# A change to a kernel

A Trainium2 kernel in Tile for eight cores. Each change is traced through the code before it is run; then its result is given, and at the end why.

## The inputs

From the reference program:

~~~python
kernel_name = 'mk_adaln_ffn_d1_seqx_r8_a5725b'
~~~

The reference program's inputs, by name, type and shape, before any split over the cores:

~~~text
x: bfloat16 [32, 128, 128]
cond_1024: bfloat16 [32, 128]
L0_cond_Wx: bfloat16 [128, 512]
L0_cond_Wh: bfloat16 [128, 512]
L0_cond_b: bfloat16 [512]
L0_ffn_norm_weight: bfloat16 [128]
L0_ffn_router_w: bfloat16 [8, 128]
L0_ffn_sw1: bfloat16 [128, 512]
L0_ffn_sb1: bfloat16 [512]
L0_ffn_sw2: bfloat16 [512, 128]
L0_ffn_sb2: bfloat16 [128]
L0_ffn_ew1: bfloat16 [8, 128, 512]
L0_ffn_eb1: bfloat16 [8, 512]
L0_ffn_ew2: bfloat16 [8, 512, 128]
L0_ffn_eb2: bfloat16 [8, 128]
~~~

## The kernel

This version passes the check below.

~~~python
import numpy as np
import concourse.bass as bass
from concourse import mybir
from concourse.masks import make_identity
from concourse.libnrt import PhysicalAddress, get_dma_mask_from_physical, logical_to_physical_core_id
ACT = mybir.ActivationFunctionType
ALU = mybir.AluOpType
F32, BF16, F16, I32 = mybir.dt.float32, mybir.dt.bfloat16, mybir.dt.float16, mybir.dt.int32
B, T = 4, 128
K = 8
HB = 4
TOL = 2.0 ** -9
E, H, D, C = 8, 512, 128, 4
BOTH_ACT = (1, 3, 6)
R2 = 32 + E + 1
WARM, SPIN, KEEP = 18, 44, 44
class Op:
    def __init__(self, prio, cost, emit, deps=(), take=(), give=(), after=0, order=()):
        (self.eng, self.cost), = cost.items()
        self.prio, self.emit, self.deps, self.order = prio, emit, list(deps), list(order)
        self.take, self.give, self.after = take, give, after
ORDER = (
    0, 1, 3, 54, 4, 55, 152, 5, 2, 57, 56, 6, 206, 153, 484, 154, 482, 489, 494, 58, 155, 493, 496, 208, 7, 59, 60,
    156, 8, 501, 485, 498, 157, 486, 61, 9, 10, 158, 207, 11, 62, 159, 12, 64, 13, 209, 161, 65, 509, 160, 14, 63,
    66, 513, 512, 162, 210, 67, 15, 518, 16, 211, 68, 17, 212, 506, 18, 69, 70, 163, 19, 213, 71, 20, 164, 516, 72,
    214, 165, 21, 73, 215, 216, 166, 74, 22, 523, 23, 217, 24, 507, 75, 492, 168, 218, 167, 476, 219, 25, 76, 77,
    26, 220, 78, 515, 27, 169, 79, 222, 221, 28, 80, 223, 170, 81, 29, 224, 30, 171, 82, 31, 172, 225, 487, 32, 83,
    226, 173, 33, 500, 85, 34, 227, 174, 84, 86, 176, 175, 35, 228, 514, 503, 517, 229, 87, 230, 177, 88, 36, 231,
    37, 178, 89, 38, 179, 232, 510, 477, 39, 502, 524, 90, 233, 180, 40, 490, 92, 91, 234, 41, 181, 93, 183, 42, 94,
    235, 95, 184, 43, 182, 185, 96, 45, 186, 237, 46, 44, 97, 187, 495, 98, 47, 99, 238, 48, 188, 100, 236, 239, 49,
    189, 101, 190, 102, 50, 191, 240, 103, 51, 478, 192, 241, 104, 193, 52, 105, 243, 53, 106, 525, 242, 194, 107,
    260, 108, 109, 110, 244, 508, 261, 111, 112, 113, 262, 519, 245, 195, 196, 263, 499, 246, 114, 115, 197, 116,
    247, 479, 198, 117, 118, 264, 480, 248, 119, 120, 199, 483, 121, 265, 122, 123, 200, 249, 124, 125, 266, 126,
    201, 285, 251, 276, 481, 267, 252, 277, 202, 287, 511, 268, 127, 304, 253, 288, 269, 250, 280, 278, 520, 254,
    279, 305, 270, 203, 128, 129, 255, 488, 286, 308, 295, 204, 130, 289, 296, 271, 256, 131, 281, 290, 272, 299,
    282, 297, 291, 298, 273, 292, 257, 312, 306, 283, 132, 274, 258, 284, 300, 307, 205, 301, 259, 275, 314, 313,
    359, 315, 309, 293, 294, 360, 316, 310, 361, 302, 317, 322, 362, 303, 323, 324, 331, 311, 340, 325, 461, 326,
    363, 467, 333, 318, 319, 464, 334, 364, 341, 458, 342, 320, 332, 465, 321, 365, 343, 327, 462, 335, 328, 344,
    468, 375, 345, 459, 376, 329, 366, 350, 330, 469, 377, 336, 379, 460, 352, 337, 346, 353, 463, 367, 338, 347,
    378, 466, 368, 351, 339, 403, 369, 380, 354, 405, 384, 470, 406, 381, 370, 348, 355, 386, 371, 349, 385, 387,
    372, 356, 382, 388, 394, 383, 395, 357, 389, 421, 358, 396, 373, 471, 398, 390, 397, 472, 391, 423, 404, 374,
    392, 399, 424, 393, 411, 407, 400, 413, 412, 422, 401, 415, 408, 402, 414, 425, 409, 416, 430, 410, 431, 432,
    417, 434, 418, 433, 439, 426, 419, 441, 427, 420, 440, 473, 442, 428, 474, 435, 429, 443, 436, 475, 444, 449,
    437, 450, 438, 451, 445, 453, 133, 452, 446, 134, 135, 136, 137, 447, 454, 448, 455, 505, 138, 139, 456, 497,
    522, 140, 141, 457, 142, 143, 144, 145, 146, 147, 521, 148, 149, 491, 504, 150, 151,
)
def input_shard_spec():
    cores = ("core_a", "core_b", "hbm")
    return {"x": (cores, None, None), "cond_1024": (cores, None)}
def kernel(tc, ins, outs):
    nc = tc.nc
    x, out = ins["x"], outs[0]
    pe, act, dve, pool, sp = nc.tensor, nc.scalar, nc.vector, nc.gpsimd, nc.sync
    with tc.sbuf_pool(name="const", bufs=1) as cp, \
            tc.sbuf_pool(name="work", bufs=2) as wp, \
            tc.sbuf_pool(name="h1p", bufs=HB) as hp, \
            tc.psum_pool(name="pb", bufs=6) as pb, \
            tc.psum_pool(name="pm", bufs=2) as pm:
        act.preload_act_table_set("sigmoid_and_others")
        xr = cp.tile([128, 2, 2, D], BF16, name="xr")
        xf = x[:, :, :].flatten().rearrange("(a p f) -> p a f", a=2, p=128)
        sp.dma_start(out=xr[:].rearrange("p a j d -> p a (j d)"), in_=xf)
        wx = cp.tile([128, 512], BF16, name="wx")
        sp.dma_start(out=wx[:], in_=ins["L0_cond_Wx"][:, :])
        wh = cp.tile([128, 512], BF16, name="wh")
        sp.dma_start(out=wh[:], in_=ins["L0_cond_Wh"][:, :])
        brow = cp.tile([128, 128], BF16, name="brow")
        pool.memset(brow[:], 0.0)
        pool.dma_start(out=brow[0:128:32, :], in_=ins["L0_cond_b"][:].rearrange("(g d) -> g d", g=4))
        zero = cp.tile([128, 128], BF16, name="zero")
        pool.memset(zero[:], 0.0)
        cond = cp.tile([128, B], BF16, name="cond")
        sp.dma_start(out=cond[:], in_=ins["cond_1024"][:, :].rearrange("b d -> d b"))
        ident = cp.tile([128, 128], BF16, name="identity")
        make_identity(nc, ident[:])
        sel = cp.tile([128, 4, T], BF16, name="sel_t")
        dve.memset(sel[:], 0.0)
        for r, slot in enumerate((0, 1, 3, 2)):
            dve.memset(sel[32 * r:32 * r + 1, slot, :], 2.0 if slot == 2 else 1.0)
        w1 = cp.tile([128, E + 1, H], BF16, name="w1")
        sp.dma_start(out=w1[:, 0:E, :], in_=ins["L0_ffn_ew1"][:, :, :].rearrange("e d h -> d e h"))
        sp.dma_start(out=w1[:, E, :], in_=ins["L0_ffn_sw1"][:, :])
        w2 = cp.tile([128, E + 1, C, D], BF16, name="w2")
        sp.dma_start(out=w2[:, 0:E], in_=ins["L0_ffn_ew2"][:, :, :].rearrange("e (p c) o -> p e c o", c=C))
        sp.dma_start(out=w2[:, E], in_=ins["L0_ffn_sw2"][:, :].rearrange("(p c) o -> p c o", c=C))
        b1b = cp.tile([128, E + 1, C], BF16, name="b1b")
        sp.dma_start(out=b1b[:, 0:E], in_=ins["L0_ffn_eb1"][:, :].rearrange("e (p c) -> p e c", c=C))
        sp.dma_start(out=b1b[:, E], in_=ins["L0_ffn_sb1"][:].rearrange("(p c) -> p c", c=C))
        b2 = cp.tile([R2, D], BF16, name="b2")
        pool.memset(b2[:], 0.0)
        for at in (0, 32):
            sp.dma_start(out=b2[at:at + E, :], in_=ins["L0_ffn_eb2"][:, :])
            sp.dma_start(out=b2[at + E:at + E + 1, :], in_=ins["L0_ffn_sb2"][:].rearrange("(a o) -> a o", a=1))
        rw = cp.tile([E, D], BF16, name="rw")
        sp.dma_start(out=rw[:], in_=ins["L0_ffn_router_w"][:, :])
        nwb = cp.tile([128, 1], BF16, name="nwb")
        sp.dma_start(out=nwb[:], in_=ins["L0_ffn_norm_weight"][:].rearrange("(p a) -> p a", a=1))
        wxg = cp.tile([128, 128], BF16, name="wxg")
        whg = cp.tile([128, 128], BF16, name="whg")
        whn = cp.tile([128, 512], BF16, name="whn")
        wxs = [wx[:, 0:128], wx[:, 128:256], wxg[:], wx[:, 256:384]]
        whs = [wh[:, 0:128], wh[:, 128:256], whg[:], wh[:, 256:384]]
        whm = [whn[:, 0:128], whn[:, 128:256], whn[:, 384:512], whn[:, 256:384]]
        xT = cp.tile([128, B, T], BF16, name="xT")
        hs = [cp.tile([128, B, T + 1], F16, name=f"hs{u}") for u in range(2)]
        dve.memset(hs[0][:], 0.0)
        bank = [pb.tile([128, 4, T], F32, name="bank", tag="z") for b in range(B)]
        spare = pb.tile([128, 128], F32, name="spare", tag="z")
        def spin():
            pe.matmul(spare[:], zero[:], zero[:], start=True, stop=True, skip_group_check=True)
        def bias(b):
            pe.matmul(bank[b][:], brow[:], sel[:], start=True, stop=False, skip_group_check=True)
        with tc.manual_schedule(engines={mybir.EngineType.PE, mybir.EngineType.DVE}):
            for n in range(WARM):
                spin()
            dve.tensor_scalar(wxg[:], wx[:, 384:512], 2.0, None, ALU.mult)
            for a in range(2):
                xps = pm.tile([128, 2, 128], BF16, name="xps", tag="m")
                for j in range(2):
                    pe.transpose(xps[:, j, :], xr[:, a, j, :], ident[:])
                dst = xT[:, 2 * a:2 * a + 2, :].rearrange("d b (q j) -> d j (b q)", j=2)
                if a == 0:
                    for b in range(2):
                        dve.tensor_copy(dst[:, :, 64 * b:64 * b + 64], xps[:, :, 64 * b:64 * b + 64])
                else:
                    act.copy(dst, xps[:])
            bias(0)
            dve.tensor_copy(hs[0][:, :, 0], cond[:])
            dve.tensor_scalar(whg[:], wh[:, 384:512], 2.0, None, ALU.mult)
            for b in range(B):
                for g in (0, 1, 3, 2):
                    pe.matmul(bank[b][:, g, :], wxs[g], xT[:, b, :], start=False, stop=False, skip_group_check=True)
                for g, w in ((0, whs[0]), (1, whs[1]), (3, whs[3]), (2, wh[:, 384:512]), (2, wh[:, 384:512])):
                    pe.matmul(bank[b][:, g, 0:1], w, hs[0][:, b, 0:1], start=False, stop=True, skip_group_check=True)
                if b < B - 1:
                    bias(b + 1)
            dve.tensor_scalar(whn[:, 0:384], wh[:, 0:384], -1.0, None, ALU.mult)
            dve.tensor_scalar(whn[:, 384:512], wh[:, 384:512], -2.0, None, ALU.mult)
        pool.tensor_copy(hs[1][:, :, 0], hs[0][:, :, 0])
        def sweep_ops(k, b, prio, prev):
            old, new = hs[k % 2], hs[(k + 1) % 2]
            bk, dt, q = bank[b], F16, {}
            def gates():
                q["gt"] = wp.tile([128, 4, T], dt, name=f"gt{b}", tag=f"gt{b}{dt}")
                act.activation(q["gt"][:], bk[:], ACT.Sigmoid)
            def take_old():
                n = 1 if k == 0 else T
                for g in range(4):
                    pe.matmul(bk[:, g, 0:n], whm[g], old[:, b, 0:n], start=False, stop=True, skip_group_check=True)
            def inp():
                q["u"] = wp.tile([128, T], F32, name=f"u{b}")
                dve.scalar_tensor_tensor(q["u"][:], q["gt"][:, 2, :], 0.5, q["gt"][:, 0, :], ALU.subtract, ALU.mult)
            def cell():
                q["cc"] = wp.tile([128, T], F32, name=f"cc{b}")
                dve.tensor_tensor_scan(q["cc"][:], q["gt"][:, 1, :], q["u"][:], 0.0, ALU.mult, ALU.add)
            def tanh():
                q["th"] = wp.tile([128, T], dt, name=f"th{b}", tag=f"th{b}{dt}")
                act.activation(q["th"][:], q["cc"][:], ACT.Tanh, scale=2.0)
            def hid():
                dve.tensor_tensor(new[:, b, 1:T + 1], q["gt"][:, 3, :], q["th"][:], ALU.mult)
            def add_new():
                for g in range(4):
                    pe.matmul(bk[:, g, :], whs[g], new[:, b, 0:T], start=False, stop=True, skip_group_check=True)
            last = k + 1 == K
            o1 = Op(prio, {"ACT": 478}, gates, prev, give=("z",) if last else (), after=0 if k or b == 0 else 420 + 560 * b)
            o2 = Op(prio, {"DVE": 202}, inp, [o1])
            o3 = Op(prio, {"DVE": 316}, cell, [o2])
            o4 = Op(prio, {"ACT": 200}, tanh, [o3])
            o5 = Op(prio, {"DVE": 135}, hid, [o4])
            if last and b == 1:
                idle = [Op(99, {"PE": 66}, spin, [o5], give=("z",) if n + 1 == KEEP else ()) for n in range(KEEP)]
                for p, n in zip(idle, idle[1:]):
                    n.deps.append(p)
                return [o1, o2, o3, o4, o5] + idle, [o5]
            if last:
                return [o1, o2, o3, o4, o5], [o5]
            o6 = Op(prio, {"PE": 110 if k == 0 else 270}, take_old, [o1])
            o7 = Op(prio, {"PE": 270}, add_new, [o5, o6])
            return [o1, o2, o6, o3, o4, o5, o7], [o7]
        hfin, hlast = hs[K % 2], hs[(K - 1) % 2]
        rT = cp.tile([128, E], BF16, name="rT")
        b1 = cp.tile([128, E + 1, C], F32, name="b1")
        pool.tensor_copy(b1[:], b1b[:])
        nb1 = cp.tile([128, E + 1, C], F32, name="nb1")
        pool.tensor_scalar(nb1[:], b1b[:], -1.0, None, ALU.mult)
        b1z = cp.tile([128, E + 1, 2, 64], BF16, name="b1z")
        pool.memset(b1z[:], 0.0)
        for e in range(E + 1):
            if e not in BOTH_ACT:
                pool.tensor_copy(b1z[:, e, :, e:e + 33:32], b1b[:, e, 2:4].unsqueeze(2).broadcast_to([128, 2, 2]))
        b2s = cp.tile([R2, D], F32, name="b2s")
        b2w = cp.tile([128, D], BF16, name="b2w")
        pool.memset(b2w[:], 0.0)
        wides = [cp.tile([128, 2, 128], BF16, name=f"wide{a}") for a in range(2)]
        wide = []
        for a in range(2):
            pool.memset(wides[a][:], 0.0)
            wide.append(wides[a][:, :, 0:64].rearrange("p j (a b) -> p j a b", a=2))
            pool.memset(wide[a][:, :, :, E:E + 1], 1.0)
        def bias_ops(prio, after):
            q = {}
            def f_mm():
                q["c"] = pm.tile([R2, D], F32, name="corr", tag="m")
                todo = [(e, c) for e in range(E + 1) for c in range(2) if e not in BOTH_ACT]
                for e, c in todo:
                    pe.matmul(q["c"][:], b1z[:, e, c, 0:R2], w2[:, e, 2 + c, :], start=(e, c) == todo[0],
                              stop=(e, c) == todo[-1])
            def f_sum():
                dve.tensor_tensor(b2s[:], q["c"][:], b2[:], ALU.add)
            def f_hi():
                dve.tensor_copy(b2w[0:R2], b2s[:])
            def f_lo():
                dve.tensor_tensor(b2w[32:R2], b2s[32:R2], b2w[32:R2], ALU.subtract)
            def f_rps():
                q["r"] = pm.tile([128, E], BF16, name="rps", tag="m")
                pe.transpose(q["r"][:], rw[:], ident[0:E, 0:E])
            def f_rT():
                dve.tensor_copy(rT[:], q["r"][:])
            r = Op(prio, {"PE": 10}, f_rps, take=("m",), after=after)
            r2 = Op(prio, {"DVE": 70}, f_rT, [r], give=("m",))
            a = Op(prio, {"PE": 800}, f_mm, take=("m",), after=after)
            b = Op(prio, {"DVE": 200}, f_sum, [a], give=("m",))
            c = Op(prio, {"DVE": 130}, f_hi, [b])
            return [r, r2, a, b, c, Op(prio, {"DVE": 200}, f_lo, [c])]
        nws = cp.tile([128, 1], F32, name="nws")
        pool.tensor_scalar(nws[:], nwb[:], float(np.sqrt(128.0)), None, ALU.mult)
        ones = cp.tile([128, 128], BF16, name="ones")
        pool.memset(ones[:], 1.0)
        mhalf = cp.tile([128, 2], F32, name="mhalf")
        pool.memset(mhalf[:], -0.5)
        ones16 = cp.tile([128, 1], F16, name="ones16")
        pool.memset(ones16[:], 1.0)
        W = [2 * D + 2, 2 * D]
        flat = [cp.tile([128, W[a]], BF16, name=f"res{a}") for a in range(2)]
        res = [flat[a][:, 0:2 * D].rearrange("p (j d) -> p j d", j=2) for a in range(2)]
        every = [cp.tile([128, 8, W[a]], BF16, name=f"every{a}") for a in range(2)]
        pool.memset(flat[0][:, 2 * D:], 0.0)
        for a in range(2):
            pool.memset(every[a][:], 0.0)
        of = out[:, :, :].flatten().rearrange("(r a p f) -> a p r f", r=8, a=2, p=128)
        def share():
            with tc.collective(replica_groups=[list(range(8))], shared_outs=[every[0][:]], sems=1) as col:
                (recv,) = col.sems
                col.remote_dma_broadcast_einops(every[0][:], flat[0][:], remote_sem=recv, repeat="R p f -> S p R f")
                col.wait_inc(recv, 16, acquire=[every[0][:]])
        def gather():
            halves = [range(4 * u, 4 * u + 4) for u in range(2)]
            with tc.collective(replica_groups=[list(range(8))], shared_outs=[every[1][:]], sems=2) as col:
                for arm in tc.SwitchCoreId([mybir.EngineType.Pool]):
                    rank = arm.logical % 8
                    phys = [logical_to_physical_core_id(arm.logical - rank + r, arm.node_id_4) for r in range(8)]
                    masks = [get_dma_mask_from_physical(p, phys[0]) for p in phys]
                    root = PhysicalAddress.from_phys(phys[0], node_id=arm.node_id_4)
                    col.remote_dma(every[1][:, rank, :], flat[1][:], remote_sem=col.sems[rank // 4],
                                   pid=root.pnc, routing_id=root.rid, dma_engine_mask=masks[rank])
                    if rank == 0:
                        for recv, h in zip(col.sems, halves):
                            col.wait_inc(recv, sum(masks[r].bit_count() for r in h),
                                         acquire=[every[1][:, h[0]:h[0] + 4, :]])
            for eng, h in zip((sp, act), halves):
                eng.dma_start(out=of[1, :, h[0]:h[0] + 4], in_=every[1][:, h[0]:h[0] + 4, 0:2 * D])
        def store():
            sp.dma_start(out=of[0], in_=every[0][:, :, 0:2 * D])
        def two(a):
            return a.rearrange("p (b t) -> p b t", b=2)
        hns, combs, combTs, accs = {}, {}, {}, {}
        order = [0, 1, 2, E, 3, 4, 5, 6, 7]
        def norm_ops(pr, prio, prev, t=""):
            t = t + str(pr)
            hsrc = hfin[:, 2 * pr:2 * pr + 2, 1:T + 1]
            q, ops = {}, []
            def step(eng, cost, emit, take=(), give=(), deps=None):
                ops.append(Op(prio, {eng: cost}, emit, (ops[-1:] or prev) if deps is None else deps, take, give))
                return ops[-1]
            def f_sq():
                q["sq"] = cp.tile([128, 256], BF16, name="sq" + t)
                dve.tensor_tensor(two(q["sq"][:]), hsrc, hsrc, ALU.mult)
            def f_sps():
                q["sps"] = pm.tile([128, 2], F32, name="sps", tag="m")
                for j in range(2):
                    pe.matmul(q["sps"][:, j:j + 1], q["sq"][:, j::2], ones[:, 0:1], start=True, stop=True)
            def f_ssum():
                q["ssum"] = cp.tile([128, 2], F32, name="ssum" + t)
                dve.tensor_scalar(q["ssum"][:], q["sps"][:], 128 * 1e-8, None, ALU.add)
            def f_pow():
                q["rtok"] = cp.tile([128, 2], F16, name="rtok" + t)
                pool.tensor_tensor(q["rtok"][:], q["ssum"][:], mhalf[:], ALU.pow)
            def f_rs():
                q["rs"] = pm.tile([128, 256], F32, name="rs", tag="m")
                for j in range(2):
                    pe.matmul(q["rs"][:, j::2], q["rtok"][:, j:j + 1].broadcast_to([128, 128]), ident[:],
                              start=True, stop=True)
            def f_hn():
                hns[pr] = cp.tile([128, 256], F16, name="hn" + t)
                dve.scalar_tensor_tensor(two(hns[pr][:]), hsrc, nws[:], two(q["rs"][:]), ALU.mult, ALU.mult)
            def f_lps():
                q["lps"] = pm.tile([128, 2, E], F32, name="lps", tag="m")
                for j in range(2):
                    pe.matmul(q["lps"][:, j, :], hns[pr][:, j::2], rT[:], start=True, stop=True)
            def f_prob():
                q["prob"] = cp.tile([128, 2, E], F32, name="prob" + t)
                act.activation(q["prob"][:], q["lps"][:], ACT.Sigmoid)
            def f_max():
                q["m8"] = cp.tile([128, 2, 8], F32, name="m8" + t)
                for j in range(2):
                    dve.max(q["m8"][:, j, :], q["prob"][:, j, :])
            def f_den():
                q["den"] = cp.tile([128, 2], F32, name="den" + t)
                dve.scalar_tensor_tensor(q["den"][:], q["m8"][:, :, 0], 1e-6, q["m8"][:, :, 1], ALU.add, ALU.add)
                dve.memset(q["m8"][:, :, 2:8], -1.0)
            def f_match():
                q["rden"] = cp.tile([128, 2], F32, name="rden" + t)
                dve.reciprocal(q["rden"][:], q["den"][:])
                q["rest"] = cp.tile([128, 2, E], F32, name="rest" + t)
                for j in range(2):
                    dve.match_replace(q["rest"][:, j, :], q["m8"][:, j, :], q["prob"][:, j, :], 0.0)
            def f_sub():
                combs[pr] = cp.tile([128, 2, E], F32, name="comb" + t)
                dve.tensor_tensor(combs[pr][:], q["prob"][:], q["rest"][:], ALU.subtract)
            def f_scale():
                dve.tensor_tensor(combs[pr][:], combs[pr][:], q["rden"][:].unsqueeze(2).broadcast_to([128, 2, E]),
                                  ALU.mult)
            def f_comb9():
                dve.tensor_copy(wide[pr][:, :, :, 0:E], combs[pr][:].unsqueeze(2).broadcast_to([128, 2, 2, E]))
            def f_cT():
                q["cT"] = pm.tile([128, 256], BF16, name="cT", tag="m")
                for j in range(2):
                    pe.transpose(q["cT"][:, 128 * j:128 * j + 128], wides[pr][:, j, :],
                                 ident[:])
            def f_combT():
                combTs[pr] = cp.tile([128, 256], BF16, name="combT" + t)
                dve.tensor_copy(combTs[pr][:], q["cT"][:])
            step("DVE", 202, f_sq)
            step("PE", 60, f_sps, take=("m",))
            step("DVE", 67, f_ssum, give=("m",))
            step("Pool", 664, f_pow)
            step("PE", 132, f_rs, take=("m",))
            hn = step("DVE", 396, f_hn, give=("m",))
            step("PE", 40, f_lps, take=("m",), deps=[hn, consts[1]])
            step("ACT", 64, f_prob, give=("m",))
            step("DVE", 154, f_max)
            step("DVE", 130, f_den)
            step("DVE", 220, f_match)
            step("DVE", 80, f_sub)
            comb = step("DVE", 80, f_scale)
            step("DVE", 120, f_comb9)
            step("PE", 140, f_cT, take=("m",))
            cT = step("DVE", 200, f_combT, give=("m",))
            return ops, hn, comb, cT
        def ffn_ops(pr, prio, hn, comb, cT, t=""):
            ops, sums = [], []
            accs[pr] = cp.tile([128, 2, D], F32, name=f"acc{t}{pr}")
            for ei, e in enumerate(order):
                def unit(ei=ei, e=e, q={}):
                    q = {}
                    pri = prio + ei
                    def first(cc):
                        def f():
                            if cc == 0:
                                q["h1"] = hp.tile([128, C, 256], BF16, name="h1")
                            q[cc] = pb.tile([128, 2, 256], F32, name="z", tag="z")
                            for u in range(2):
                                c = 2 * cc + u
                                pe.matmul(q[cc][:, u, :], w1[:, e, c::C], hns[pr][:], start=True, stop=True)
                        return f
                    def relu(c):
                        def f():
                            act.activation(q["h1"][:, c, :], q[c // 2][:, c % 2, :], ACT.Relu, bias=b1[:, e, c:c + 1])
                        return f
                    def relu_left():
                        dve.tensor_tensor(q["h1"][:, 2:4, :], q[1][:],
                                          nb1[:, e, 2:4].unsqueeze(2).broadcast_to([128, 2, 256]), ALU.max)
                    def second(j):
                        def f():
                            if j == 0:
                                q["o"] = pb.tile([128, 2, D], F32, name="o", tag="z")
                            for c in range(C):
                                pe.matmul(q["o"][:, j, :], q["h1"][:, c, j::2], w2[:, e, c, :], start=(c == 0),
                                          stop=(c == C - 1 and e != E))
                            if e == E:
                                pe.matmul(q["o"][:, j, :], combTs[pr][:, 128 * j:128 * j + 128], b2w[:],
                                          start=False, stop=True)
                        return f
                    def add(j):
                        def f():
                            acc, o = accs[pr], q["o"]
                            if e == E:
                                dve.tensor_tensor(acc[:], o[:], acc[:], ALU.add)
                                return
                            dst = res[pr][:, j, :] if e == order[-1] else acc[:, j, :]
                            dve.scalar_tensor_tensor(dst, o[:, j, :], combs[pr][:, j, e:e + 1],
                                                     xr[:, pr, j, :] if ei == 0 else acc[:, j, :], ALU.mult, ALU.add)
                        return f
                    l0 = Op(pri + 0.5, {"PE": 262}, first(0), [hn], take=("h1", "z"))
                    l1 = Op(pri + 0.5, {"PE": 262}, first(1), [hn], order=[l0], take=("z",))
                    r0 = Op(pri, {"ACT": 358}, relu(0), [l0])
                    r1 = Op(pri, {"ACT": 358}, relu(1), [l0], order=[r0], give=("z",))
                    if e in BOTH_ACT:
                        r2 = Op(pri, {"ACT": 358}, relu(2), [l1])
                        r3 = Op(pri, {"ACT": 358}, relu(3), [l1], order=[r2], give=("z",))
                        rs = [r0, r1, r2, r3]
                    else:
                        rs = [r0, r1, Op(pri, {"DVE": 602}, relu_left, [l1], give=("z",))]
                    m0 = Op(pri, {"PE": 265 if e != E else 331}, second(0), rs + ([cT, consts[-1]] if e == E else []), take=("z",))
                    m1 = Op(pri, {"PE": 265 if e != E else 331}, second(1), order=[m0], give=("h1",))
                    if e == E:
                        a = [Op(pri, {"DVE": 335}, add(0), [m1] + sums[-1:], give=("z",))]
                    else:
                        a = [Op(pri, {"DVE": 263}, add(0), [m1, comb] + sums[-1:])]
                        a.append(Op(pri, {"DVE": 263}, add(1), [m1, comb] + sums[-1:], order=[a[0]], give=("z",)))
                    sums.append(a[-1])
                    ops.extend([l0, l1] + rs + [m0, m1] + a)
                unit()
            return ops
        diff = cp.tile([128, B * T], F32, name="diff")
        good = cp.tile([128, B * T], BF16, name="good")
        sure = cp.tile([128, 1], F16, name="sure")
        flag = cp.tile([1, 1], I32, name="flag")
        def check_ops(prio, prev, results):
            ops, q = [], {}
            for b in range(B):
                cols = slice(b * T, b * T + T)
                def f_diff(b=b, cols=cols):
                    pool.tensor_tensor(diff[:, cols], hfin[:, b, 1:T + 1], hlast[:, b, 1:T + 1], ALU.subtract)
                def f_mul(cols=cols):
                    pool.tensor_tensor(diff[:, cols], diff[:, cols], diff[:, cols], ALU.mult)
                def f_good(cols=cols):
                    pool.tensor_scalar(good[:, cols], diff[:, cols], TOL * TOL, None, ALU.is_le)
                ops.append(Op(prio, {"Pool": 300}, f_diff, prev[b]))
                ops.append(Op(prio, {"Pool": 330}, f_mul, ops[-1:]))
                ops.append(Op(prio, {"Pool": 400}, f_good, ops[-1:]))
            def f_cols():
                q["c"] = pm.tile([128, 1], F32, name="cnt", tag="m")
                for b in range(B):
                    pe.matmul(q["c"][:], good[:, b * T:b * T + T], ones[:, 0:1], start=(b == 0), stop=(b == B - 1))
            def f_mark():
                dve.tensor_scalar(flat[0][:, 2 * D:2 * D + 1], q["c"][:], B * T - 0.5, None, ALU.is_gt)
            def f_share():
                share()
                store()
            def f_sure():
                dve.tensor_reduce(sure[:], every[0][:, :, 2 * D], axis=mybir.AxisListType.X, op=ALU.min)
            def f_total():
                q["n"] = pm.tile([1, 1], F32, name="total", tag="m")
                pe.matmul(q["n"][:], sure[:], ones16[:], start=True, stop=True)
            def f_flag():
                dve.tensor_scalar(flag[:], q["n"][:], 127.5, None, ALU.is_lt)
            ops.append(Op(prio, {"PE": 120}, f_cols, ops[2::3], take=("m",)))
            ops.append(Op(prio, {"DVE": 70}, f_mark, ops[-1:], give=("m",)))
            ops.append(Op(prio, {"Pool": 3600}, f_share, ops[-1:] + results))
            ops.append(Op(prio, {"DVE": 70}, f_sure, ops[-1:]))
            ops.append(Op(prio, {"PE": 30}, f_total, ops[-1:], take=("m",)))
            ops.append(Op(prio, {"DVE": 70}, f_flag, ops[-1:], give=("m",)))
            return ops
        consts = bias_ops(15, 9000)
        steps, ends = [], []
        for b in range(B):
            prev = []
            for k in range(K):
                ops, prev = sweep_ops(k, b, k + 1.1 * (b // 2), prev)
                steps += ops
            ends.append(prev)
        for pr in range(2):
            norm, hn, comb, cT = norm_ops(pr, 0, ends[2 * pr] + ends[2 * pr + 1])
            ffn = ffn_ops(pr, 20 + 20 * pr, hn, comb, cT)
            steps += norm + ffn
            if pr == 0:
                done = ffn[-1:]
        check = check_ops(15, [e + norm[3:4] for e in ends], done)
        steps += check + consts
        steps += [Op(99, {"PE": 107}, spin, after=150 * n) for n in range(SPIN)]
        Eng = mybir.EngineType
        with tc.manual_schedule(engines={Eng.PE, Eng.Activation, Eng.DVE, Eng.Pool}):
            for n in ORDER:
                steps[n].emit()
        _, (bad,) = nc.values_load_multi_w_load_instructions(flag[0:1, 0:1], min_val=0, max_val=1)
        with tc.If(bad > 0):
            hst = cp.tile([128, B], F16, name="hst")
            cst = cp.tile([128, B], F32, name="cst")
            dve.tensor_copy(hst[:], hfin[:, :, 0])
            dve.memset(cst[:], 0.0)
            with tc.For_i(0, T, 1) as t:
                bk = pm.tile([128, 4, B], F32, name="bk", tag="m")
                pe.matmul(bk[:], brow[:], sel[:, :, 0:B], start=True, stop=False, skip_group_check=True)
                for g in range(4):
                    pe.matmul(bk[:, g, :], wxs[g], xT[:, :, bass.ds(t, 1)], start=False, stop=False,
                              skip_group_check=True)
                    pe.matmul(bk[:, g, :], whs[g], hst[:], start=False, stop=True, skip_group_check=True)
                sg = wp.tile([128, 4, B], F32, name="sgf")
                act.activation(sg[:], bk[:], ACT.Sigmoid)
                gg = wp.tile([128, B], F32, name="ggf")
                dve.tensor_scalar(gg[:], sg[:, 2, :], 2.0, -1.0, ALU.mult, ALU.add)
                dve.tensor_tensor(gg[:], gg[:], sg[:, 0, :], ALU.mult)
                dve.tensor_tensor(cst[:], cst[:], sg[:, 1, :], ALU.mult)
                dve.tensor_tensor(cst[:], cst[:], gg[:], ALU.add)
                act.activation(gg[:], cst[:], ACT.Tanh)
                dve.tensor_tensor(hst[:], gg[:], sg[:, 3, :], ALU.mult)
                pool.tensor_copy(hfin[:, :, bass.ds(t + 1, 1)].rearrange("p b a -> p (b a)"), hst[:])
            for pr in range(2):
                ops, hn, comb, cT = norm_ops(pr, 0, [], "f")
                for op in ops + ffn_ops(pr, 0, hn, comb, cT, "f"):
                    op.emit()
            share()
            store()
        gather()
~~~

## The check

Each version is built for the chip and then run in the instruction-level simulator with its race detector on. The run must end, and the outputs must be finite and agree with the reference within bounds. A version can fail by a data race, a semaphore race, a deadlock, NaN or inf, wrong values, a read of memory that it has not written, or a refusal by the build. The simulator fills memory that was never written with NaN and refuses most reads of bytes that still belong to an earlier tile. Tile gives a tile its slot at its first write; tiles of one tag take their slots in the order in which the code first writes them, while other ready work may be reordered; a deadlock over slots is found when the kernel is built.

## Change 1, to the kernel above

~~~diff
--- before.py
+++ after.py
@@ -149,7 +149,7 @@
                     pe.matmul(bk[:, g, 0:n], whm[g], old[:, b, 0:n], start=False, stop=True, skip_group_check=True)
             def inp():
                 q["u"] = wp.tile([128, T], F32, name=f"u{b}")
-                dve.scalar_tensor_tensor(q["u"][:], q["gt"][:, 2, :], 0.5, q["gt"][:, 0, :], ALU.subtract, ALU.mult)
+                (pool if b==3 else dve).scalar_tensor_tensor(q["u"][:], q["gt"][:, 2, :], 0.5, q["gt"][:, 0, :], ALU.subtract, ALU.mult)
             def cell():
                 q["cc"] = wp.tile([128, T], F32, name=f"cc{b}")
                 dve.tensor_tensor_scan(q["cc"][:], q["gt"][:, 1, :], q["u"][:], 0.0, ALU.mult, ALU.add)
@@ -157,7 +157,7 @@
                 q["th"] = wp.tile([128, T], dt, name=f"th{b}", tag=f"th{b}{dt}")
                 act.activation(q["th"][:], q["cc"][:], ACT.Tanh, scale=2.0)
             def hid():
-                dve.tensor_tensor(new[:, b, 1:T + 1], q["gt"][:, 3, :], q["th"][:], ALU.mult)
+                (pool if b==2 and k%2 else dve).tensor_tensor(new[:, b, 1:T + 1], q["gt"][:, 3, :], q["th"][:], ALU.mult)
             def add_new():
                 for g in range(4):
                     pe.matmul(bk[:, g, :], whs[g], new[:, b, 0:T], start=False, stop=True, skip_group_check=True)
~~~

### Trace

1. Hunk one, in `inp()`: for `b==3` the op moves from VectorE to GpSimd. It reads `gt3` planes 2 and 0 (F16, [128,128] each) and writes `u3` (F32, `wp`, 2 slots). Hunk two, in `hid()`: for `b==2` and odd k the product moves to GpSimd. It reads `gt2` plane 3 and `th2` (F16) and writes `new[:, 2, 1:129]` (F16). No shape, tag, index, PSUM bank or explicit semaphore changes.

2. Does `pool` exist in scope? `pe, act, dve, pool, sp = nc.tensor, nc.scalar, nc.vector, nc.gpsimd, nc.sync` binds it. `b` and `k` are parameters of `sweep_ops`, so each closure holds its own pair: b=3 gives eight moved `inp` calls, and b=2 with k=1,3,5,7 gives four moved `hid` calls.

3. Does any moved operand sit in PSUM? The Trainium skill states that GpSimd cannot access PSUM. `gates()` has ScalarE read `bk` and write `q["gt"]` from `wp`, an SBUF pool; `th`, `u` and `hs` are SBUF as well. Every moved operand is in SBUF.

4. Are the instructions legal on GpSimd? The second is a `tensor_tensor` mult; `pool.tensor_tensor` already stands in `f_pow`, with F32 inputs and F16 output, and in `f_mul`. The first is `scalar_tensor_tensor`, which the printed kernel issues only on `dve`. Its ops, `subtract` and `mult`, each appear on `pool` in `f_diff` and `f_mul`; its scalar is the immediate 0.5, and it has two tensor inputs. The Trainium skill does not say whether that form is accepted on GpSimd. This remains the one open build risk.

5. Does the manual order cover Pool? The sweep runs under `engines={Eng.PE, Eng.Activation, Eng.DVE, Eng.Pool}`, so Pool issues in `ORDER`. The `{"DVE": 202}` and `{"DVE": 135}` labels in `Op` are only stored by the printed code; the emission loop calls `steps[n].emit()` alone.

6. Could the in-order Pool stream form a cycle? Index ranges: b=0 is 0..53, b=1 is 54..151 (54 plus 44 idles), b=2 is 152..205, b=3 is 206..259, norm 0 is 260..275, ffn 0 is 276..358, norm 1 is 359..374, ffn 1 is 375..457, check is 458..475. First b=3 trip: 206 (gates), 207 (`inp`), 209 (`cell`) appear in that order. b=2, k=1: 159, 160, 162, 163, 164 (`hid`), 165 (`add_new`), again in order. Last trips: 255, 256, 257, 258, 259 and 201, 202, 203, 204, 205. Pool's `f_pow` 263 comes after 262, and 263 depends only on pair 0's chain. Pool checks start at 461 and 458, after 205 and 259; `f_share` 470 follows them. Each Pool op waits only on ops emitted earlier, so no cycle arises.

7. Is `u3` slot reuse ordered? At k=0 Pool writes slot 0 and k=1 slot 1; k=2 returns to slot 0 after the k=0 scan on VectorE has read it. Tile supplies that release and the Pool-to-VectorE wait at 209. k=7 takes slot 1 after k=5's scan. Same byte size as before.

8. Is `hs` ordered? k=1 writes `hs[0][:, 2, 1:129]`; the earlier reader is take_old/add_new on TensorE. In k=1 `take_old` reads `old`, which is `hs[1]`, while `add_new` of k=1 reads `hs[0]` after the Pool write. Tile's access tracking covers RAW and WAR across engines. At k=7 the target is `hs[0]`=`hfin`, read by `f_sq` on VectorE and by `f_diff` on Pool.

9. Does the Pool-to-Pool read at `f_diff` cross cores? The Trainium skill says a Q7 core owns 16 fixed partitions and may run ahead of the others. Writer and reader use partitions 0..127 with no partition shift, so each core reads its own bytes; Tile tracks the dependency besides.

10. Values: (gt2 − 0.5)·gt0 goes to F32, and gt3·th rounds to F16, as before. Contention on the shared port only delays. `hs` column 0 is untouched.

11. Weighing: dataflow, slots, order and values close. The riskiest new access is Pool's write of `new[:, 2, 1:T+1]`, closed by Tile's tracking: its readers, `add_new` at k=1, 3, 5, `take_old` at k=2, 4, 6 and `f_sq`, `f_hn` and `f_diff` after k=7, come later in emission order. The residual risk is a build refusal of `scalar_tensor_tensor` on GpSimd. The forecast is a pass.

Verdict before the run: it passes the check (chance of passing: 73 in 100).

### Result

The version was refused by the build.

~~~text
ValueError: I-366: Engine Pool is invalid for TensorScalarPtr instruction. Must be DVE. A scalar_tensor_tensor runs only on the Vector engine (DVE), and the compiler refuses the program. Use nc.vector.scalar_tensor_tensor
~~~

## Trying a fix

Step 4 found this open build risk. The message, I-366, refuses Pool for TensorScalarPtr: it is the `scalar_tensor_tensor` in `inp()` when `b==3`, and it must be DVE. To keep Pool's work, subtract and multiply need separate instructions with the F32 intermediate.

~~~diff
--- before.py
+++ after.py
@@ -150,5 +150,9 @@
             def inp():
                 q["u"] = wp.tile([128, T], F32, name=f"u{b}")
-                (pool if b==3 else dve).scalar_tensor_tensor(q["u"][:], q["gt"][:, 2, :], 0.5, q["gt"][:, 0, :], ALU.subtract, ALU.mult)
+                if b == 3:
+                    pool.tensor_scalar(q["u"][:], q["gt"][:, 2, :], 0.5, None, ALU.subtract)
+                    pool.tensor_tensor(q["u"][:], q["u"][:], q["gt"][:, 0, :], ALU.mult)
+                else:
+                    dve.scalar_tensor_tensor(q["u"][:], q["gt"][:, 2, :], 0.5, q["gt"][:, 0, :], ALU.subtract, ALU.mult)
             def cell():
                 q["cc"] = wp.tile([128, T], F32, name=f"cc{b}")
~~~

Both Pool forms already stand in the kernel, and `f_mul` also works in place. The F32 tile `u3` holds the difference, so no tile is added and the arithmetic stays the same. Both instructions stay on the same partitions and before the scan in `ORDER`. The new risks are the mixed F32 and F16 inputs of the Pool product and a fault in the moved `hid` that the refusal hid. Both look small, so a pass is likely. Chance of passing: 88 in 100.

The patched version passed the check.

The pass confirms that the Pool `tensor_scalar` and `tensor_tensor` pair builds and keeps the values within bounds, though the patched version was not run on a chip. The patch cures the fault. It gives up the single fused instruction: each of the eight `b==3` calls now issues two on Pool. The moved `hid` calls passed only together with this pair, so neither is proven alone. The printed code shows no other place to mend.

## Why change 1 failed

The refusal depends on the engine and the instruction alone: a `scalar_tensor_tensor` is accepted only on VectorE. That rule comes from the message. No operand, wait or slot takes part in it, and any one of the eight `b==3` calls, k = 0 to 7, is enough. Before the change `inp()` issued the instruction on `dve` for every batch, which kept these lines within the rule.

On a chip. The build refuses this version, so no program exists and nothing reaches a chip.

The trace in hindsight. Step 4 named the deciding point and left it open, but its argument from the separate operations does not bear on it. The step found that the printed kernel issues `scalar_tensor_tensor` "only on `dve`", then argued from the parts: `subtract` and `mult` "each appear on `pool` in `f_diff` and `f_mul`". Those are `tensor_tensor` calls, a different instruction, so they say nothing about the fused form. Step 11 named the right risk yet ranked it below a pass.

The printed code gave a strong hint and no proof: `inp`, `f_hn`, `f_den` and `add` all use `dve.scalar_tensor_tensor`, while Pool is given `tensor_tensor`, `tensor_scalar`, `tensor_copy` and `memset`. The patched version stays within that list.

Step 6 states that "Each Pool op waits only on ops emitted earlier", but it checked only a few trips. Its index for `f_share` is false: the twelve per-batch Pool checks are 458 to 469, 470 is `f_cols` on TensorE, 471 is `f_mark`, and `f_share` is 472. `ORDER` still places 472 after all of these, so the conclusion stands.

Step 8 names an earlier TensorE reader for the k=1 write. Before that write TensorE has read only column 0 of `hs[0][:, 2, :]`, which the write does not touch; overlapping earlier readers exist only from k=3 on. Step 9 calls a core's 16 partitions fixed, while in a Pool compute instruction the cores are counted from the start partition of the operand. Its conclusion holds: the operands start at partition 0, so each core reads back its own partitions and the hazard between cores does not arise.

To carry over. When a change moves an instruction to another engine, check that this exact instruction is accepted there; the legality of its separate ALU operations in other Pool instructions does not show it. In particular, `scalar_tensor_tensor` must stay on VectorE.
